# A change to a kernel

A Trainium2 kernel in raw Bass. Each change is traced through the code before it is run; then its result is given, and at the end why.

## The inputs

From the reference program:

~~~python
kernel_name = 'mk_early_fusion_embed_d1_tok_img768_r4_3b362c'
~~~

The reference program's inputs, by name, type and shape:

~~~text
x: float32 [8, 3, 128, 128]
x_txt: int32 [8, 128]
itok_BS_0_4999: int32 [8, 128]
mask_BS_i0_1: int32 [8, 128]
pos_BS: int32 [8, 128]
L0_tok_patch_w: float32 [192, 3, 16, 16]
L0_tok_patch_b: float32 [192]
L0_tok_ln_g: float32 [192]
L0_tok_ln_b: float32 [192]
L0_tok_qkv_w: float32 [192, 576]
L0_tok_qkv_b: float32 [576]
L0_tok_proj_w: float32 [192, 192]
L0_tok_proj_b: float32 [192]
L0_tok_ff1_w: float32 [192, 768]
L0_tok_ff1_b: float32 [768]
L0_tok_ff2_w: float32 [768, 192]
L0_tok_ff2_b: float32 [192]
L0_txt_word_table: float32 [30522, 192]
L0_txt_domain_table: float32 [1250, 128]
L0_txt_pos_table: float32 [128, 192]
L0_txt_type_table: float32 [2, 192]
L0_txt_proj_w: float32 [192, 128]
L0_txt_proj_b: float32 [192]
L0_txt_ln_gamma: float32 [192]
L0_txt_ln_beta: float32 [192]
L0_attn_ln1_g: float32 [192]
L0_attn_ln1_b: float32 [192]
L0_attn_attn_qkv_w: float32 [192, 576]
L0_attn_attn_qkv_b: float32 [576]
L0_attn_attn_proj_w: float32 [192, 192]
L0_attn_attn_proj_b: float32 [192]
L0_attn_ssm_qkv_w: float32 [192, 576]
L0_attn_ssm_qkv_b: float32 [576]
L0_attn_ssm_out_w: float32 [192, 192]
L0_attn_ssm_out_b: float32 [192]
L0_attn_ssm_ln_g: float32 [192]
L0_attn_ssm_ln_b: float32 [192]
L0_attn_out_w: float32 [192, 192]
L0_attn_out_b: float32 [192]
L0_attn_mlp_w1: float32 [192, 768]
L0_attn_mlp_b1: float32 [768]
L0_attn_mlp_w2: float32 [768, 192]
L0_attn_mlp_b2: float32 [192]
L0_attn_lnm_g: float32 [192]
L0_attn_lnm_b: float32 [192]
L0_ffn_gate_w: float32 [16, 192]
L0_ffn_shared_wg: float32 [2, 192, 768]
L0_ffn_shared_wu: float32 [2, 192, 768]
L0_ffn_shared_wd: float32 [2, 768, 192]
L0_ffn_wg: float32 [16, 192, 768]
L0_ffn_wu: float32 [16, 192, 768]
L0_ffn_wd: float32 [16, 768, 192]
~~~

## The kernel

This version passes the check below. Parts that the changes do not touch are left out, as marked.

~~~python
import numpy as np
import concourse.bass as bass
from concourse import mybir
from contextlib import ExitStack
F32 = mybir.dt.float32
I32 = mybir.dt.int32
U32 = mybir.dt.uint32
ALU = mybir.AluOpType
ACT = mybir.ActivationFunctionType
AX = mybir.AxisListType
B = 8
IMG = 64
TXT = 128
L = IMG + TXT
D = 192
KC = 2
DC = D // KC
FF = 768
FM = FF // 128
NH, DH = 12, 16
HG = NH // 4
NI = B * IMG
IT = NI // 128
PAIRS = B // 2
PT = 2 * L
TP = PT // 128
NT = PAIRS * TP
NTOK = B * L
QC = L // 2
E_R, E_S = 16, 2
NE = E_R + E_S
TOPK = 2
RT = (TOPK * NTOK + E_R * 127) // 128
# ... lines 34 to 47 left out
for _name, _n in [("patch_b", D), ("tok_v_b", D), ("tok_ff2_b", D), ("txt_proj_b", D), ("v_b", 2 * D),
# ... lines 49 to 52 left out
def build(nc, a, out):
    ctx = ExitStack()
    with ctx:
# ... lines 56 to 59 left out
        ident = sb("ident", [128, 128])
        ones = sb("ones", [1, 512])
# ... lines 62 to 77 left out
        minus_half = sb("minus_half", [128, 4])
# ... lines 79 to 82 left out
        h_sb = sb("h_sb", [128, IT + B + 2, D])
# ... lines 84 to 87 left out
        earlier = sb("earlier", [128, 128])
        ones_sq = sb("ones_sq", [128, 128])
        steps = sb("steps", [128, NT])
        tile_no = sb("tile_no", [1, RT])
        st = sb("st", [128, TP, 6])
        mv = sb("mv", [128, 4, 2])
        ve = sb("ve", [128, 4])
        rs = sb("rs", [128, 4])
        PS = ctx.enter_context(nc.psum_tensor("PS", [128, 8, 512], F32))
# ... lines 97 to 99 left out
        ld_txt = sem("ld_txt")
        ld_attn = sem("ld_attn")
        ld_moe = sem("ld_moe")
        ld_idx = sem("ld_idx")
        gathered = [sem(f"gathered{b}") for b in range(B)]
# ... lines 105 to 107 left out
        names = """patch_mm a_ve a_rs a_z a_zT a_xg a_x a_ff1 a_h a_ff2 a_y a_mm a_q a_k a_vmm a_v a_s a_sub a_exp
            a_pT a_ptc a_o a_on a_oT a_at a_pj a_x1 a_hmm h_img
            t_tp t_dT t_dc t_pm t_ve t_rs t_z t_g h_txt
# ... lines 111 to 117 left out
        S = {n: sem(n) for n in names}
# ... lines 119 to 128 left out
        w_txt = tb("w_txt", [128, D])
        pe_tab = tb("pe_tab", [DC, KC, IMG])
        gam_txt = tb("gam_txt", [128, D])
        bet_txt = tb("bet_txt", [128, D])
        patches = tb("patches", [128, FM, NI])
        zA = tb("zA", [128, IT, D])
# ... lines 135 to 139 left out
        tv = tb("tv", [IMG, B, NH, DH + 1])
        pA = tb("pA", [128, 2, NH, IMG])
        mxA = tb("mxA", [128, NH])
        ptA = tb("ptA", [IMG, NH, 128])
        rcA = tb("rcA", [128, NH])
        oA = tb("oA", [128, IT, NH, DH])
        aTA = tb("aTA", [DC, KC, NI])
        ids = tb("ids", [128, 4, B], I32)
        words = tb("words", [128, B, D])
        types = tb("types", [128, B, D])
        poss = tb("poss", [128, B, D])
        dom = tb("dom", [128, B, 128])
        domT = tb("domT", [128, 2, 128])
        zT_ = tb("z_txt", [128, 2, D])
        mvT = tb("mvT", [128, B, 2])
        veT = tb("veT", [128, B])
        rsT = tb("rsT", [128, B])
        stT = tb("stT", [128, 6])
# ... lines 158 to 192 left out
        before = tb3("before", [128, NT, E_R])
# ... lines 194 to 198 left out
        base = tb3("base", [128, E_R])
# ... lines 200 to 219 left out
        def row(name, n=D):
            return rows[0:1, ROWS[name]:ROWS[name] + n]
# ... lines 222 to 229 left out
                rounds = (RT - first - last) // 2
                with eng.Fori(0, rounds) as r:
                    for k in range(2):
                        i = first + k
                        tile(r * 2 + i, r + i // 2, i % 2)
                for i in range(first + 2 * rounds, RT):
                    tile(i, i // 2, i % 2)
            return outer
        block = ctx.enter_context(nc.Block())
        @block.sync
        def _(sp):
            for dst, name in ((w_patch, "w_patch"), (patches, "patches")):
# ... lines 242 to 252 stand in the diff
                sp.dma_start(dst[:, :, :], a[name]).then_inc(ld_attn, 16)
# ... lines 254 to 264 stand in the diff
                sp.dma_start(w_sgu[:, e, 0, :, :], a["shared_wg"][e]).then_inc(ld_moe, 16)
                sp.dma_start(w_sgu[:, e, 1, :, :], a["shared_wu"][e]).then_inc(ld_moe, 16)
                sp.dma_start(w_sdn[:, e, :, :], a["shared_wd"][e]).then_inc(ld_moe, 16)
            sp.wait_ge(S["d_slot"], 1)
            sp.wait_ge(S["scattered"], 16 * TOPK * NT)
            def load(i, n, j):
                static = isinstance(i, int)
                if not static or i >= 2:
                    sp.wait_ge(S["r_u"], i - 1)
                at = slice(i, i + 1) if static else bass.ds(i, 1)
                e = sp.value_load(expert[0:1, at], min_val=0, max_val=E_R - 1)
                for k, name in enumerate(("wg", "wu")):
                    sp.dma_start(w_rgu[:, j, k, :, :], a[name][bass.ds(e, 1)].rearrange("o p c n -> p (o c) n")).then_inc(S[f"r_w{j}"], 16)
                if not static or i >= 2:
                    sp.wait_ge(S["r_xT"], i - 1)
                sp.dma_start(xs[:, j:j + 1, :], x_tiles[at].rearrange("o p d -> p o d")).then_inc(S[f"r_x{j}"], 16)
            in_order(load)(sp, 2, 1)
            for s in range(3):
                sp.wait_ge(S["final"], 4 * (s + 1))
                for t in range(4 * s, 4 * s + 4):
                    p, t = divmod(t, TP)
                    if t == 0:
                        for k in range(2):
                            sp.dma_start(out[2 * p + k, 0:IMG, :], acc[IMG * k:IMG * k + IMG, TP * p, :]).then_inc(stored, 16)
                    else:
                        sp.dma_start(out[2 * p + t - 1, IMG:L, :], acc[:, TP * p + t, :]).then_inc(stored, 16)
            sp.wait_ge(stored, 16 * 2 * B)
        @block.gpsimd
        def _(pool):
            pool.memset(ones[:, :], 1.0).then_inc(set_up, 1)
            pool.memset(minus_half[:, :], -0.5).then_inc(set_up, 1)
            pool.wait_ge(set_up, 2)
            pool.memset(zeros[:, :], 0.0)
            pool.memset(ones_sq[:, :], 1.0)
            pool.memset(h_sb[:, IT + B:IT + B + 2, :], 0.0)
            pool.memset(tv[:, :, :, DH:DH + 1], 1.0).then_inc(set_up, 1)
            pool.dma_start(ids[:, :, :], a["ids"]).then_inc(ld_idx, 16)
            pool.wait_ge(ld_idx, 16)
            for b in range(B):
                for j, (dst, table) in enumerate(((words, "word_table"), (types, "type_table"), (poss, "pos_table"),
                                                  (dom, "domain_table"))):
# ... lines 306 to 325 stand in the diff
            pool.memset(va[:, :, :, :, DH:DH + 1], 1.0)
            pool.memset(va[:, :, :, :, DH + 1:HS], 0.0).then_inc(set_up, 1)
            pool.memset(sm[:, :, :, :], NEG).then_inc(set_up, 1)
            pool.memset(tiny[:, :], 1e-4).then_inc(set_up, 1)
            def deviations(v, r, n):
                pool.wait_ge(S[v], n + 1)
                pool.tensor_tensor(rs[:, 0:TP], ve[:, 0:TP], minus_half[:, 0:TP], ALU.pow).then_inc(S[r], 1)
            def fetch_pair(n):
                pool.tensor_copy(hp[:, 0:1, :], h_sb[:, n:n + 1, :] if isinstance(n, int) else h_sb[:, bass.ds(n, 1), :]
                                 ).then_inc(S["b_hp"], 1)
                pool.tensor_copy(hp[:, 1:3, :], h_sb[:, IT:IT + 2, :] if isinstance(n, int) else h_sb[:, bass.ds(n * 2 + IT, 2), :]
                                 ).then_inc(S["b_hp"], 1)
# ... lines 338 to 341 left out
            with pool.Fori(0, PAIRS) as it:
                n = 0
                for g in range(HG):
                    for ty in (2, 3):
                        pool.wait_ge(S["b_e"], it * (2 * HG) + (n + 1))
                        pool.tensor_tensor(carrier_p[:, :], minus_half[:, 0:1], minus_half[:, 1:2], ALU.add)
# ... lines 348 to 350 left out
                        pool.tensor_tensor(qk[:, ty, g, :], qk[:, ty, g, :], ee[:, ty - 2, :], ALU.add).then_inc(S["b_phi"], 1)
# ... lines 352 to 354 left out
                def scale_group(n):
# ... lines 356 to 358 left out
                    pool.tensor_tensor(aoT[:, :, g, IMG * bb:IMG * bb + IMG], o[:, :, 0:IMG], d[:, :, 0:IMG], ALU.mult)
                    pool.tensor_tensor(aoT[:, :, g, 128 + TXT * bb:128 + TXT * bb + TXT], o[:, :, IMG:L], d[:, :, IMG:L],
                                       ALU.mult).then_inc(S["b_ao"], 1)
                for u in range(2 * NH):
# ... lines 363 to 365 left out
                    pool.tensor_tensor(qx[:, u % 2, :, :], qk[:, 0:3:2, h // 4, L * bb:L * bb + L],
                                       head_rows[:, h % 4:h % 4 + 1].rearrange("p (a b) -> p a b", a=1).broadcast_to([128, 2, L]),
                                       ALU.mult).then_inc(S["b_qx"], 1)
# ... lines 369 to 374 left out
                pool.tensor_tensor(hx[:, :, :], hp[:, :, :], x2[:, :, :], ALU.add).then_inc(S["c_hx"], 1)
# ... lines 376 to 390 left out
            in_order(store)(pool, 1, 0)
            pool.wait_ge(S["r_st0"], 16 * ((RT + 1) // 2))
            pool.wait_ge(S["r_st1"], 16 * (RT // 2))
            for t in range(NT):
                for k in range(TOPK):
                    pool.indirect_dma_start(yg[k][:, t, :], None, y_slots,
                                            bass.IndirectOffsetOnAxis(ap=slot[:, k, t:t + 1].bitcast(U32), axis=0)
                                            ).then_inc(S[f"fetched{t // 4}"], 16)
        @block.scalar
        def _(act):
            act.wait_ge(ld_const, 48)
            act.wait_ge(S["a_zT"], IT)
# ... lines 403 to 416 stand in the diff
            for w in range(B):
# ... lines 418 to 423 stand in the diff
                act.wait_ge(S["a_pT"], i + 1)
                if i >= 1:
# ... lines 426 to 443 stand in the diff
                for c in range(KC):
                    seq = xnT[:, c, :].rearrange("p (b s) -> p b s", b=2)
                    for lo, hi, src in ((0, IMG, PS[0:DC, c, 0:128]), (IMG, L, PS[0:DC, c, 128:PT])):
                        act.activation(seq[:, :, lo:hi], src.rearrange("p (b s) -> p b s", b=2), ACT.Identity,
                                       bias=col("ln1_b", c, DC), scale=col("ln1_g", c, DC)).then_inc(S["b_xn"], 1)
                for g in range(HG):
                    act.wait_ge(S["b_mm"], it * (4 * HG) + (4 * g + 2))
                    act.activation(qk[:, 1, g, :], PS[:, 1, 0:PT], ACT.Identity, bias=col("k_b", g)).then_inc(S["b_k"], 1)
                    for ty, bias in ((2, "q2_b"), (3, "k2_b")):
                        act.wait_ge(S["b_r"], it * (2 * HG) + (2 * g + ty - 1))
                        if g >= 1:
                            act.wait_ge(S["b_phi"], it * (2 * HG) + (2 * (g - 1) + ty - 1))
                        act.activation(ee[:, ty - 2, :], PS[:, ty, 0:PT], ACT.Exp, bias=col(bias, g)).then_inc(S["b_e"], 1)
                for k in range(4):
                    act.wait_ge(S["b_vmm"], it * 4 + (k + 1))
                    act.activation(va[:, k, :, :, 0:DH].rearrange("p t h e -> p (t h) e"),
                                   PS[0:QC, 4 + k % 2, 0:2 * D].rearrange("p (h e) -> p h e", e=DH), ACT.Copy
                                   ).then_inc(S["b_v"], 1)
                def weights_out(u):
# ... lines 463 to 465 left out
                    act.activation(pts[:, u % 2, :], PS[0:QC, 3, 0:2 * L], ACT.Copy).then_inc(S["b_ptc"], 1)
                def group_out(n):
# ... lines 468 to 470 left out
                    act.activation(o_raw[:, n % 2, :], PS[:, 5 + n % HG, 0:2 * L], ACT.Copy).then_inc(S["b_oc"], 1)
# ... lines 472 to 484 left out
                def gain(done, ready, dst, g_name, b_name, bank):
                    act.wait_ge(S[ready], it * TP + TP)
                    for c in range(KC):
                        act.activation(dst[:, c, :], PS[0:DC, bank + c, 0:PT], ACT.Identity, bias=col(b_name, c, DC),
# ... lines 489 to 495 left out
                act.activation(x3T[:, :, bass.ds(it * PT, PT)], PS[0:DC, 0:KC, 0:PT], ACT.Copy).then_inc(S["c_x3s"], 1)
# ... lines 497 to 508 left out
            def tokens_out(i, j):
                act.wait_ge(S["r_xT"], i + 1)
                act.activation(xt[:, j, :, :], PS[0:DC, 6 + j, 0:KC * 128].rearrange("p (c t) -> p c t", c=KC), ACT.Copy
                               ).then_inc(S["r_xe"], 1)
            def results_out(i, n, j):
# ... lines 514 to 516 left out
                act.activation(ys[:, j, :], PS[:, 4 + j, 0:D], ACT.Copy).then_inc(S["r_ye"], 1)
# ... lines 518 to 533 left out
        def _(dve):
# ... lines 535 to 537 left out
            def link(ins, alone=False):
                links[0] += 1
                ins.then_inc(vs, 1)
                dve.wait_ge(vs, links[1] + links[0])
                if alone:
                    carry()
            def statistics(src, k, eps, s, m, v):
                link(dve.bn_stats(s, src), True)
                link(dve.bn_aggr(m[:, k, :], s))
                return dve.tensor_scalar(v[:, k:k + 1], m[:, k, 1:2], eps, None, ALU.add)
            dve.wait_ge(ld_const, 48)
            dve.tensor_scalar(phi_b[:, :], cols[:, COLS["q2_b"]:COLS["q2_b"] + 2 * HG], 1e-4, None, ALU.add)
            for i in range(IT):
                dve.wait_ge(S["patch_mm"], i + 1)
                statistics(PS[:, i, 0:D], i, 1e-5, st[:, 0, :], mv, ve).then_inc(S["a_ve"], 1)
            for i in range(IT):
                dve.wait_ge(S["a_rs"], i + 1)
                dve.tensor_scalar(zA[:, i, :], PS[:, i, 0:D], mv[:, i, 0:1], rs[:, i:i + 1], ALU.subtract, ALU.mult
                                  ).then_inc(S["a_z"], 1)
            dve.wait_ge(ld_tok, 7 * 16)
            for c in range(KC):
# ... lines 559 to 573 stand in the diff
                if i >= 2:
                    dve.wait_ge(S["a_pT"], i - 1)
# ... lines 576 to 583 stand in the diff
                                  ).then_inc(S["a_on"], 1)
            for c in range(KC):
# ... lines 586 to 602 stand in the diff
                for t in range(TP):
                    if arrive is not None:
                        link(arrive(t), True)
                    ins = dve.bn_stats(st[:, t, :], src(t))
                link(ins, True)
                for t in range(TP):
                    ins = dve.bn_aggr(mv[:, t, :], st[:, t, :])
                link(ins)
                dve.tensor_scalar(ve[:, 0:TP], mv[:, 0:TP, 1], 1e-5, None, ALU.add).then_inc(S[v], 1)
                dve.wait_ge(S[r], n + 1)
                for t in range(TP):
                    dve.tensor_scalar(dst(t), src(t), mv[:, t, 0:1], rs[:, t:t + 1], ALU.subtract, ALU.mult
# ... lines 615 to 622 left out
            with dve.Fori(0, PAIRS) as it:
                links[0], links[1] = 0, it * LINKS_PER_PAIR + straight
                for g in range(HG):
                    dve.wait_ge(S["b_mm"], it * (4 * HG) + (4 * g + 1))
                    dve.tensor_scalar(qk[:, 0, g, :], PS[:, 0, 0:PT], col("q_b", g), DH ** -0.5, ALU.add, ALU.mult
                                      ).then_inc(S["b_q"], 1)
                    for ty in (2, 3):
                        dve.wait_ge(S["b_mm"], it * (4 * HG) + (4 * g + ty + 1))
                        dve.tensor_scalar(qk[:, ty, g, :], PS[:, ty, 0:PT], phi_b[:, HG * (ty - 2) + g:HG * (ty - 2) + g + 1], 1e-4,
                                          ALU.add, ALU.max
# ... lines 633 to 641 left out
                for u in range(2 * NH):
# ... lines 643 to 650 left out
                    dve.reduce_max(nm[:, u % 2, :], sm[:, u % 2, :, :], AX.X, negate=True).then_inc(S["b_nm"], 1)
# ... lines 652 to 654 left out
                    dve.tensor_tensor(lin[:, u % 2, :], PS[0:QC, 2, 0:L + QC], causal[:, :], ALU.mult
# ... lines 656 to 663 left out
                for c in range(KC):
                    dve.wait_ge(S["c_pj"], it * KC + (c + 1))
                    dve.wait_ge(S["c_sl"], it * KC + (c + 1))
                    dve.scalar_tensor_tensor(uT[:, c, :], PS[0:DC, 6 + c, 0:PT], col("attn_proj_b", c, DC), slT[:, c, :],
                                             ALU.add, ALU.add).then_inc(S["c_u"], 1)
                def x2_tile(t):
                    dve.wait_ge(S["c_mm"], it * TP + (t + 1))
                    return dve.tensor_tensor(x2[:, t, :], PS[:, t, 0:D], xl[:, t, :], ALU.add)
# ... lines 672 to 674 left out
                def h2_tile(t):
                    dve.wait_ge(S["c_ff2"], it * TP + (t + 1))
                    return dve.tensor_tensor(acc[:, bass.ds(it * TP + t, 1), :], PS[:, 4 + t:5 + t, 0:D], hx[:, t:t + 1, :], ALU.add)
# ... lines 678 to 683 left out
            def over(v):
                return v.rearrange("p (t o) -> p t o", o=1).broadcast_to([128, NT, E_R])
            logits = PS[:, 2, 0:NT * E_R].rearrange("p (t e) -> p t e", e=E_R)
            link(dve.reduce_max(r1[:, 0, :], logits, AX.X))
            dve.tensor_tensor(lg[:, :, :], logits, over(r1[:, 0, :]), ALU.subtract).then_inc(S["c_ls"], 1)
            dve.wait_ge(S["c_ex"], 1)
            link(dve.reduce_sum(r1[:, 1, :], lg[:, :, :], AX.X))
            link(dve.reciprocal(r1[:, 1, :], r1[:, 1, :]))
            link(dve.tensor_tensor(lg[:, :, :], lg[:, :, :], over(r1[:, 1, :]), ALU.mult))
            for k in range(TOPK):
                top, first, hot = r1[:, 2 + k, :], r1[:, 0, :], chosen[:, k, :, :]
                link(dve.reduce_max(top, lg[:, :, :], AX.X))
                link(dve.tensor_tensor(hot, lg[:, :, :], over(top), ALU.is_equal))
                link(dve.tensor_tensor(hot, hot, rank[:, :, :], ALU.mult))
                link(dve.reduce_max(first, hot, AX.X))
                link(dve.tensor_tensor(hot, rank[:, :, :], over(first), ALU.is_equal))
                if k == 0:
                    link(dve.scalar_tensor_tensor(lg[:, :, :], hot, -2.0, lg[:, :, :], ALU.mult, ALU.add))
            link(dve.tensor_tensor(r1[:, 0, :], r1[:, 2, :], r1[:, 3, :], ALU.add))
            link(dve.tensor_scalar(r1[:, 0, :], r1[:, 0, :], 1e-8, None, ALU.add))
            link(dve.reciprocal(r1[:, 0, :], r1[:, 0, :]))
            for k in range(TOPK):
                dve.tensor_tensor(weight[:, k, :], r1[:, 2 + k, :], r1[:, 0, :], ALU.mult).then_inc(S["c_cw"], 1)
            dve.wait_ge(ld_moe, 16 * (3 + 3 * E_S))
            dve.tensor_tensor(mask[:, :, :], chosen[:, 0, :, :], chosen[:, 1, :, :], ALU.add).then_inc(S["d_m"], 1)
            dve.memset(ones_e[:, :], 1.0)
            link(dve.memset(before[:, 0, :], 0.0))
            dve.wait_ge(S["d_cnt"], 2)
            in_tile = PS[:, 5, 0:NT * E_R].rearrange("p (t e) -> p t e", e=E_R)
            for t in range(NT):
                dst = before[:, t + 1, :] if t + 1 < NT else count[:, :]
                link(dve.tensor_tensor(dst, before[:, t, :], in_tile[:, t, :], ALU.add))
            def per_expert(v, n):
                return v.rearrange("p (e o) -> p e o", o=1).broadcast_to([v.shape[0], E_R, n])
            def to_all(v, n):
                return v.rearrange("p (o e) -> p o e", o=1).broadcast_to([v.shape[0], n, v.shape[1]])
            link(dve.tensor_tensor(beyond[:, :, :], per_expert(count[:, :], NT), to_all(steps[:, :], E_R), ALU.is_gt))
            link(dve.reduce_sum(tiles_of[:, :], beyond[:, :, :], AX.X))
            link(dve.tensor_tensor_scan(ends[:, :], ones_e[:, :], tiles_of[:, :], 0.0, ALU.mult, ALU.add))
            link(dve.tensor_tensor(base[:, :], ends[:, :], tiles_of[:, :], ALU.subtract))
            link(dve.tensor_scalar(base[:, :], base[:, :], 128.0, None, ALU.mult))
            rank_in = PS[:, 4, 0:NT * E_R].rearrange("p (t e) -> p t e", e=E_R)
            link(dve.tensor_tensor(at_slot[:, :, :], rank_in, before[:, :, :], ALU.add))
            link(dve.tensor_tensor(at_slot[:, :, :], at_slot[:, :, :], to_all(base[:, :], NT), ALU.add))
            for k in range(TOPK):
                link(dve.tensor_tensor(pick[:, :, :], at_slot[:, :, :], chosen[:, k, :, :], ALU.mult))
                link(dve.reduce_sum(slot_f[:, k, :], pick[:, :, :], AX.X))
            link(dve.tensor_copy(slot[:, :, :], slot_f[:, :, :]))
            link(dve.tensor_tensor(passed[:, :, :], to_all(ends[0:1, :], RT),
                                   tile_no[:, :].rearrange("p (i o) -> p i o", o=1).broadcast_to([1, RT, E_R]), ALU.is_le))
            link(dve.reduce_sum(expert_f[:, :], passed[:, :, :], AX.X))
            link(dve.tensor_scalar(expert_f[:, :], expert_f[:, :], float(E_R - 1), None, ALU.min))
# ... lines 736 to 738 left out
            def shared(e):
                with dve.Fori(0, 3) as s:
                    for m in range(FM):
                        n = e * 3 * FM + m
                        dve.wait_ge(S["e_sg"], s * FM + (n + 1))
                        dve.tensor_tensor(gu[:, m, :], sg[:, m % 2, :], PS[:, 2 + m % 2, :], ALU.mult).then_inc(S["e_gu"], 1)
                    for t in range(4):
                        dve.wait_ge(S["e_dn"], s * 4 + (12 * e + t + 1))
                        res = acc[:, bass.ds(s * 4 + t, 1), :]
                        dve.scalar_tensor_tensor(res, PS[:, 4 + t:5 + t, 0:D], 1.0 / E_S, res, ALU.mult, ALU.add
                                                 ).then_inc(S["e_acc"], 1)
            def routed_sum(s):
                dve.wait_ge(S[f"fetched{s}"], 16 * TOPK * 4)
                dve.wait_ge(S["e_acc"], 4 + NT + 4 * (s + 1))
                for t in range(4 * s, 4 * s + 4):
                    for k in range(TOPK):
                        ins = dve.scalar_tensor_tensor(acc[:, t, :], yg[k][:, t, :], weight[:, k, t:t + 1], acc[:, t, :],
                                                       ALU.mult, ALU.add)
                        if k == 0:
                            link(ins)
                    ins.then_inc(S["final"], 1)
            shared(0)
            def hidden(i, n, j):
                dve.wait_ge(S["r_sg"], i + 1)
                dve.wait_ge(S["r_u"], i + 1)
                dve.tensor_tensor(rh[:, j, :], rsg[:, j, :], PS[:, 2:4, :].rearrange("p a b -> p (a b)")[:, 0:FF], ALU.mult
# ... lines 765 to 770 left out
        def _(pe):
            def accumulate(dst, pairs):
                for k, (lhs, rhs) in enumerate(pairs):
                    mm = pe.matmul(dst, lhs, rhs, start=(k == 0), stop=(k == len(pairs) - 1))
                return mm
            pe.wait_ge(ld_patch, 32)
            pe.wait_ge(ld_const, 48)
            pe.wait_ge(set_up, 3)
            for i in range(IT):
                accumulate(PS[:, i, 0:D], [(patches[:, j, 128 * i:128 * i + 128], w_patch[:, j, :]) for j in range(FM)]
                           + [(ones[:, 0:128], row("patch_b"))]).then_inc(S["patch_mm"], 1)
            for i in range(IT):
                pe.wait_ge(S["a_z"], i + 1)
                for c in range(KC):
# ... lines 785 to 802 stand in the diff
                    j = 2 * g + (w is w_tk)
                    if g == 2:
# ... lines 805 to 810 stand in the diff
                accumulate(PS[0:IMG, 6 + w % 2, 0:D],
                           [(y1T[:, c, IMG * w:IMG * w + IMG], w_tv[:, c, :]) for c in range(KC)]
                           + [(ones[:, 0:IMG], row("tok_v_b"))]).then_inc(S["a_vmm"], 1)
            def img_scores(i):
                if i >= 1:
# ... lines 816 to 827 stand in the diff
            pe.wait_ge(S["a_v"], B)
            for i in range(IT):
                if i + 1 < IT:
                    img_scores(i + 1)
                pe.wait_ge(S["a_exp"], i + 1)
                if i >= 1:
                    pe.wait_ge(S["a_ptc"], i)
                for k in range(NH):
# ... lines 836 to 855 stand in the diff
                           ).then_inc(S["a_pj"], 1)
            pe.wait_ge(S["a_x1"], KC)
            tok_up(y1T, FM, 2)
            pe.wait_ge(S["a_h"], 2 * FM)
            for i in range(IT):
                if i >= 2:
                    pe.wait_ge(S["h_img"], i - 1)
                at = slice(128 * i, 128 * i + 128)
                dst = PS[:, 6 + i % 2, :]
                for k, (lhs, rhs) in enumerate([(h1T[:, m, at], w_tff2[:, m, :]) for m in range(FM)]
                                               + [(ones[:, 0:128], row("tok_ff2_b"))]):
                    pe.matmul(dst[:, 0:D], lhs, rhs, start=(k == 0), stop=False)
# ... lines 868 to 884 stand in the diff
                def turned(z, ready, done, bank):
                    for t in range(TP):
                        pe.wait_ge(S[ready], it * TP + (t + 1))
                        for c in range(KC):
                            mm = pe.transpose(PS[0:DC, bank + c, 128 * t:128 * t + 128], z(t)[:, DC * c:DC * c + DC], ident[:, :])
                        mm.then_inc(S[done], 1)
                turned(lambda t: zn[:, t, :], "b_z", "b_zT", 0)
                pe.wait_ge(S["b_xn"], it * 4 + 4)
                for g in range(HG):
                    for ty in range(4):
                        if g >= 1:
                            if ty == 0:
# ... lines 897 to 902 left out
                        accumulate(PS[:, ty, 0:PT], [(w_qk[:, ty, c, 128 * g:128 * g + 128], xnT[:, c, :]) for c in range(KC)]
                                   ).then_inc(S["b_mm"], 1)
                for k in range(4):
                    if k >= 2:
                        pe.wait_ge(S["b_v"], it * 4 + (k - 1))
                    accumulate(PS[0:QC, 4 + k % 2, 0:2 * D],
                               [(xnT[:, c, QC * k:QC * k + QC], w_v[:, c, :]) for c in range(KC)]
                               + [(ones[:, 0:QC], row("v_b", 2 * D))]).then_inc(S["b_vmm"], 1)
# ... lines 911 to 915 left out
                def scores(u):
# ... lines 917 to 921 left out
                    for q in range(2):
                        mm = pe.matmul(PS[0:QC, u % 2, L * q:L * q + L], qx[:, u % 2, 0, QC * q:QC * q + QC],
                                       qk[:, 1, g, seq:seq + L], start=True, stop=True)
                    mm.then_inc(S["b_s"], 1)
                    if u >= 1:
                        pe.wait_ge(S["b_lin"], it * (2 * NH) + u)
                    for k in range(2):
                        mm = pe.matmul(PS[0:QC, 2, L * k:L * k + L - QC * k], qk[:, 3, g, seq + QC * k:seq + QC * k + QC],
                                       qx[:, u % 2, 1, QC * k:L], start=True, stop=True)
                    mm.then_inc(S["b_att"], 1)
                def turn(u):
# ... lines 933 to 935 left out
                    for k in range(2):
                        for q in range(2):
                            mm = pe.transpose(PS[0:QC, 3, L * k + QC * q:L * k + QC * q + QC],
                                              pb[:, u % 2, q, QC * k:QC * k + QC], ident[0:QC, 0:QC])
                    mm.then_inc(S["b_pT"], 1)
                def values(u):
# ... lines 942 to 950 left out
                    for k in range(2):
                        mm = pe.matmul(o[:, L + QC * k:2 * L], va[:, 2 * bb + k, 1, h, :], lin[:, u % 2, L * k:L * k + L - QC * k],
                                       start=(k == 0), stop=(k == 1))
                    mm.then_inc(S["b_o"], 1)
                def denominators(n):
# ... lines 956 to 959 left out
                    pe.matmul(PS[:, 4, L:2 * L], tiny[:, :], ones[:, 0:L], start=False, stop=True).then_inc(S["b_dn"], 1)
# ... lines 961 to 973 left out
                for t in range(TP):
                    accumulate(PS[:, t, 0:D], [(aoT[:, 1, g, tiles[t]], w_sout[:, g, :]) for g in range(HG)]
                               + [(ones[:, 0:128], row("ssm_out_b"))]).then_inc(S["c_so"], 1)
                for c in range(KC):
                    accumulate(PS[0:DC, 6 + c, 0:PT], [(w_aproj[:, g, DC * c:DC * c + DC], aoT[:, 0, g, :]) for g in range(HG)]
# ... lines 979 to 981 left out
                for t in range(TP):
                    accumulate(PS[:, t, 0:D], [(uT[:, c, tiles[t]], w_out[:, c, :]) for c in range(KC)]
                               + [(ones[:, 0:128], row("out_b"))]).then_inc(S["c_mm"], 1)
                turned(lambda t: z[:, t, :], "c_z2", "c_z2T", 4)
                pe.wait_ge(S["c_m"], it * KC + KC)
                for m in range(FM):
                    if m >= 4:
                        pe.wait_ge(S["c_h"], it * FM + (m - 3))
                    accumulate(PS[:, m % 4, 0:PT], [(w_m1[:, c, 128 * m:128 * m + 128], mT[:, c, :]) for c in range(KC)]
                               ).then_inc(S["c_ff1"], 1)
                pe.wait_ge(S["c_h"], it * FM + FM)
                for t in range(TP):
                    accumulate(PS[:, 4 + t, 0:D], [(hT[:, m, tiles[t]], w_m2[:, m, :]) for m in range(FM)]
                               + [(ones[:, 0:128], row("mlp_b2"))]).then_inc(S["c_ff2"], 1)
                turned(lambda t: z[:, t, :], "c_x3", "c_x3T", 0)
                pe.wait_ge(S["c_x3s"], it + 1)
            for t in range(NT):
                mm = accumulate(PS[:, 2, E_R * t:E_R * t + E_R],
                                [(x3T[:, c, 128 * t:128 * t + 128], w_gate[:, c, :]) for c in range(KC)])
            mm.then_inc(S["c_lg"], 1)
            pe.wait_ge(ld_moe, 16 * (3 + 3 * E_S))
            pe.wait_ge(S["d_m"], 1)
            for k, w in enumerate((earlier, ones_sq)):
# ... lines 1005 to 1007 left out
            def shared(e):
                with pe.Fori(0, 3) as s:
                    x = x3T[:, :, bass.ds(s * 512, 512)]
                    for m in range(FM):
                        n = e * 3 * FM + m
                        pe.wait_ge(S["e_gu"], s * FM + (n + 1))
                        for k in range(2):
                            mm = accumulate(PS[:, 2 * k + m % 2, :],
                                            [(w_sgu[:, e, k, c, 128 * m:128 * m + 128], x[:, c, :]) for c in range(KC)])
                        mm.then_inc(S["e_up"], 1)
                    pe.wait_ge(S["e_gu"], s * FM + ((e * 3 + 1) * FM + 2))
                    for t in range(4):
                        pe.wait_ge(S["e_acc"], s * 4 + (12 * e + t + 1))
                        accumulate(PS[:, 4 + t, 0:D], [(gu[:, m, 128 * t:128 * t + 128], w_sdn[:, e, m, :]) for m in range(FM)]
# ... lines 1022 to 1025 left out
            def turn_tokens(n, j):
                pe.wait_ge(S[f"r_x{j}"], n * 16 + 16)
                for c in range(KC):
                    mm = pe.transpose(PS[0:DC, 6 + j, 128 * c:128 * c + 128], xs[:, j, DC * c:DC * c + DC], ident[:, :])
                mm.then_inc(S["r_xT"], 1)
            def down(i, n, j):
# ... lines 1032 to 1034 left out
                accumulate(PS[:, 4 + j, 0:D], [(rh[:, j, 128 * m:128 * m + 128], w_rdn[:, j, m, :]) for m in range(FM)]
                           ).then_inc(S["r_y"], 1)
            turn_tokens(0, 0)
            def up(i, n, j):
# ... lines 1039 to 1041 left out
                for k, (done, read) in enumerate((("r_g", "r_sg"), ("r_u", "r_h"))):
                    if not static or i >= 1:
                        pe.wait_ge(S[read], i)
                    for m in range(FM):
                        mm = accumulate(PS[:, 2 * k + m // 4, 128 * (m % 4):128 * (m % 4) + 128],
                                        [(w_rgu[:, j, k, c, 128 * m:128 * m + 128], xt[:, j, c, :]) for c in range(KC)])
                    mm.then_inc(S[done], 1)
# ... lines 1049 to 1056 left out
def layout(i):
# ... lines 1058 to 1069 left out
    x = i["x"].reshape(B, 3, 8, 16, 8, 16).transpose(1, 3, 5, 0, 2, 4).reshape(FF, NI)
# ... lines 1071 to 1079 left out
    a["w_txt"] = np.ascontiguousarray(i["L0_txt_proj_w"].T)
    a["gam_txt"] = np.ascontiguousarray(np.broadcast_to(i["L0_txt_ln_gamma"], (128, D)))
    a["bet_txt"] = np.ascontiguousarray(np.broadcast_to(i["L0_txt_ln_beta"], (128, D)))
# ... lines 1083 to 1100 left out
    r = {"patch_b": i["L0_tok_patch_b"], "tok_v_b": tb[2 * D:], "tok_ff2_b": i["L0_tok_ff2_b"], "txt_proj_b": i["L0_txt_proj_b"],
# ... lines 1102 to 1111 left out
    a["ident"] = np.eye(128, dtype=f)
    a["earlier"] = np.triu(np.ones((128, 128), f), 1)
    a["steps"] = np.ascontiguousarray(np.broadcast_to(np.arange(NT, dtype=f) * f(128), (128, NT)))
    sums = (np.arange(128) // HS) * HS + DH
# ... lines 1116 to 1118 left out
    a["tile_no"] = np.arange(RT, dtype=f)[None]
# ... lines 1120 to 1124 left out
    a["rank"] = np.ascontiguousarray(np.broadcast_to(np.arange(E_R, 0, -1, dtype=f), (128, NT, E_R)))
    ang = np.arange(IMG, dtype=f)[:, None] / np.power(f(10000.0), f(2.0) * np.arange(D // 2, dtype=f)[None] / f(D))
    pe = np.zeros((IMG, D), f)
# ... lines 1128 to 1130 left out
def kernel(**inputs):
# ... lines 1132 to 1137 left out
    out = nc.dram_tensor("out_h", (B, L, D), F32, kind="ExternalOutput").ap()
# ... lines 1139 to 1141 left out
~~~

## The check

Each version is built for the chip and then run in the instruction-level simulator with its race detector on. The run must end, and the outputs must be finite and agree with the reference within bounds. A version can fail by a data race, a semaphore race, a deadlock, NaN or inf, wrong values, a read of memory that it has not written, or a refusal by the build. The simulator fills memory that was never written with NaN and refuses most reads of bytes that still belong to an earlier tile.

## Change 1, to the kernel above

~~~diff
--- before.py
+++ after.py
@@ -242,11 +242,11 @@
                 sp.dma_start(dst[:, :, :], a[name]).then_inc(ld_patch, 16)
             for dst, name in ((ident, "ident"), (cols, "cols"), (rows, "rows")):
                 sp.dma_start(dst[:, :], a[name]).then_inc(ld_const, 16)
+            for dst, name in ((w_txt, "w_txt"), (gam_txt, "gam_txt"), (bet_txt, "bet_txt")):
+                sp.dma_start(dst[:, :], a[name]).then_inc(ld_txt, 16)
             for dst, name in ((pe_tab, "pe_tab"), (w_tff1, "w_tff1"), (w_tff2, "w_tff2"), (w_tq, "w_tq"),
                               (w_tk, "w_tk"), (w_tv, "w_tv"), (w_tproj, "w_tproj")):
                 sp.dma_start(dst[:, :, :], a[name]).then_inc(ld_tok, 16)
-            for dst, name in ((w_txt, "w_txt"), (gam_txt, "gam_txt"), (bet_txt, "bet_txt")):
-                sp.dma_start(dst[:, :], a[name]).then_inc(ld_txt, 16)
             sp.dma_start(w_qk[:, :, :, :], a["w_qk"]).then_inc(ld_attn, 16)
             for dst, name in ((keep, "keep"), (rank, "rank"), (w_v, "w_v"), (w_aproj, "w_aproj"), (w_sout, "w_sout"),
                               (w_out, "w_out"), (w_m1, "w_m1"), (w_m2, "w_m2"), (w_gate, "w_gate")):
@@ -254,11 +254,11 @@
             sp.dma_start(causal[:, :], a["causal"]).then_inc(ld_attn, 16)
             for dst, name in ((pick_sum, "pick_sum"), (head_rows, "head_rows")):
                 sp.dma_start(dst[:, :], a[name]).then_inc(ld_attn, 16)
+            for dst, name in ((earlier, "earlier"), (steps, "steps"), (tile_no, "tile_no")):
+                sp.dma_start(dst[:, :], a[name]).then_inc(ld_moe, 16)
             sp.wait_ge(set_up, 3)
             sp.dma_start(x_slots.rearrange("(i p) d -> p i d", p=128),
                          zeros[:, :].rearrange("p (o d) -> p o d", o=1).broadcast_to([128, RT, D])).then_inc(S["zeroed"], 16)
-            for dst, name in ((earlier, "earlier"), (steps, "steps"), (tile_no, "tile_no")):
-                sp.dma_start(dst[:, :], a[name]).then_inc(ld_moe, 16)
             sp.wait_ge(S["h_img"], IT)
             sp.wait_ge(S["h_txt"], B)
             for e in range(E_S):
@@ -306,20 +306,25 @@
                     pool.indirect_dma_start(dst[:, b, :], None, a[table],
                                             bass.IndirectOffsetOnAxis(ap=ids[:, j, b:b + 1].bitcast(U32), axis=0)
                                             ).then_inc(gathered[b], 16)
-            for i in range(IT):
-                pool.wait_ge(S["a_ve"], i + 1)
-                pool.tensor_tensor(rs[:, i:i + 1], ve[:, i:i + 1], minus_half[:, 0:1], ALU.pow).then_inc(S["a_rs"], 1)
+                if b == 3:
+                    for i in range(IT):
+                        pool.wait_ge(S["a_ve"], i + 1)
+                        pool.tensor_tensor(rs[:, i:i + 1], ve[:, i:i + 1], minus_half[:, 0:1], ALU.pow).then_inc(S["a_rs"], 1)
             for b in range(B):
                 pool.wait_ge(gathered[b], 64)
                 pool.tensor_tensor(types[:, b, :], types[:, b, :], poss[:, b, :], ALU.add).then_inc(S["t_tp"], 1)
             pool.wait_ge(ld_txt, 48)
-            for b in range(B):
-                pool.wait_ge(S["t_ve"], b + 1)
-                pool.tensor_tensor(rsT[:, b:b + 1], veT[:, b:b + 1], minus_half[:, 0:1], ALU.pow).then_inc(S["t_rs"], 1)
+            def text_gain(b):
                 pool.wait_ge(S["t_z"], b + 1)
                 pool.tensor_tensor(zT_[:, b % 2, :], zT_[:, b % 2, :], gam_txt[:, :], ALU.mult).then_inc(S["t_g"], 1)
                 pool.wait_ge(S["t_g"], b + 1)
                 pool.tensor_tensor(h_sb[:, IT + b, :], zT_[:, b % 2, :], bet_txt[:, :], ALU.add).then_inc(S["h_txt"], 1)
+            for b in range(B):
+                pool.wait_ge(S["t_ve"], b + 1)
+                pool.tensor_tensor(rsT[:, b:b + 1], veT[:, b:b + 1], minus_half[:, 0:1], ALU.pow).then_inc(S["t_rs"], 1)
+                if b >= 1:
+                    text_gain(b - 1)
+            text_gain(B - 1)
             pool.wait_ge(S["h_img"], IT)
             pool.wait_ge(S["h_txt"], B)
             pool.wait_ge(ld_attn, 13 * 16)
@@ -403,14 +408,23 @@
             for c in range(KC):
                 act.activation(xT[:, c, :], PS[0:DC, 4 + c, :], ACT.Identity, bias=col("tok_ln_b", c, DC),
                                scale=col("tok_ln_g", c, DC)).then_inc(S["a_xg"], 1)
+            def domain_out(b):
+                act.wait_ge(S["t_dT"], b + 1)
+                if b >= 2:
+                    act.wait_ge(S["t_pm"], b - 1)
+                act.activation(domT[:, b % 2, :], PS[:, 6, 0:128], ACT.Copy).then_inc(S["t_dc"], 1)
             def gelu_tanh(base):
                 for m in range(FM):
                     bank = m % 4 if base == 0 else 2 + m % 4
                     act.wait_ge(S["a_ff1"], base + m + 1)
                     act.activation(h1T[:, m, :], PS[:, bank, :], ACT.Gelu_apprx_tanh, bias=col("tok_ff1_b", m)
                                    ).then_inc(S["a_h"], 1)
+                    if base == 0:
+                        domain_out(m)
             gelu_tanh(0)
             for g in range(HG):
+                if g <= 1:
+                    domain_out(FM + g)
                 j = 2 * g + 1
                 act.wait_ge(S["a_mm"], j + 1)
                 act.activation(tk[:, g, :], PS[:, j % 4, :], ACT.Identity, bias=col("tok_k_b", g)).then_inc(S["a_k"], 1)
@@ -418,6 +432,10 @@
                 act.wait_ge(S["a_vmm"], w + 1)
                 act.activation(tv[:, w, :, 0:DH], PS[0:IMG, 6 + w % 2, 0:D].rearrange("p (h e) -> p h e", e=DH),
                                ACT.Copy).then_inc(S["a_v"], 1)
+            def outputs_out(i):
+                act.wait_ge(S["a_oT"], i + 1)
+                act.activation(aTA[:, :, 128 * i:128 * i + 128], PS[0:DC, 7, 256:512].rearrange("p (c t) -> p c t", c=KC),
+                               ACT.Copy).then_inc(S["a_at"], 1)
             for i in range(IT):
                 act.wait_ge(S["a_sub"], i + 1)
                 act.activation(pA[:, i % 2, :, :], pA[:, i % 2, :, :], ACT.Exp).then_inc(S["a_exp"], 1)
@@ -426,18 +444,13 @@
                     act.wait_ge(S["a_o"], i)
                 act.activation(ptA[:, :, :].rearrange("p h q -> p (h q)"),
                                PS[0:IMG, 4:7, :].rearrange("p a b -> p (a b)"), ACT.Copy).then_inc(S["a_ptc"], 1)
-                act.wait_ge(S["a_oT"], i + 1)
-                act.activation(aTA[:, :, 128 * i:128 * i + 128], PS[0:DC, 7, 256:512].rearrange("p (c t) -> p c t", c=KC),
-                               ACT.Copy).then_inc(S["a_at"], 1)
+                if i >= 1:
+                    outputs_out(i - 1)
+            outputs_out(IT - 1)
             gelu_tanh(FM)
             for i in range(IT):
                 act.wait_ge(S["a_hmm"], i + 1)
                 act.activation(h_sb[:, i, :], PS[:, 6 + i % 2, 0:D], ACT.Copy).then_inc(S["h_img"], 1)
-            for b in range(B):
-                act.wait_ge(S["t_dT"], b + 1)
-                if b >= 2:
-                    act.wait_ge(S["t_pm"], b - 1)
-                act.activation(domT[:, b % 2, :], PS[:, b % 2, 0:128], ACT.Copy).then_inc(S["t_dc"], 1)
             act.wait_ge(set_up, 6)
             with act.Fori(0, PAIRS) as it:
                 act.wait_ge(S["b_zT"], it * TP + TP)
@@ -559,15 +572,33 @@
                 dve.wait_ge(S["a_xg"], c + 1)
                 v = xT[:, c, :].rearrange("p (b s) -> p b s", s=IMG)
                 dve.tensor_tensor(v, v, pe_tab[:, c:c + 1, :].broadcast_to([DC, B, IMG]), ALU.add).then_inc(S["a_x"], 1)
+            def text_sum(b):
+                dve.wait_ge(S["t_pm"], b + 1)
+                link(dve.tensor_tensor(words[:, b, :], PS[:, 7, 0:D], words[:, b, :], ALU.add))
+                dve.wait_ge(S["t_tp"], b + 1)
+                link(dve.tensor_tensor(words[:, b, :], words[:, b, :], types[:, b, :], ALU.add))
+                statistics(words[:, b, :], b, 1e-12, stT[:, :], mvT, veT).then_inc(S["t_ve"], 1)
+                if b >= 1:
+                    text_norm(b - 1)
+            def text_norm(b):
+                dve.wait_ge(S["t_rs"], b + 1)
+                if b >= 2:
+                    dve.wait_ge(S["h_txt"], b - 1)
+                dve.tensor_scalar(zT_[:, b % 2, :], words[:, b, :], mvT[:, b, 0:1], rsT[:, b:b + 1], ALU.subtract, ALU.mult
+                                  ).then_inc(S["t_z"], 1)
+            for b in range(FM - 1):
+                text_sum(b)
             for c in range(KC):
                 dve.wait_ge(S["a_ff2"], c + 1)
                 dve.tensor_scalar(y1T[:, c, :], PS[0:DC, 4 + c, :], col("tok_ff2_b", c, DC), None, ALU.add
                                   ).then_inc(S["a_y"], 1)
             for g in range(HG):
+                text_sum(FM - 1 + g)
                 dve.wait_ge(S["a_mm"], 2 * g + 1)
                 dve.tensor_scalar(tq[:, g, :], PS[:, (2 * g) % 4, :], col("tok_q_b", g), DH ** -0.5, ALU.add, ALU.mult
                                   ).then_inc(S["a_q"], 1)
-            for i in range(IT):
+            text_norm(B - 1)
+            def less_maximum(i):
                 dve.wait_ge(S["a_s"], i + 1)
                 sc = PS[:, 0:4, 0:HG * IMG].rearrange("p r (g k) -> p r g k", k=IMG)
                 link(dve.reduce_max(mxA[:, :].rearrange("p (r g) -> p r g", r=4), sc, AX.X))
@@ -576,8 +607,15 @@
                 dve.tensor_tensor(pA[:, i % 2, :, :].rearrange("p (r g) k -> p r g k", r=4), sc,
                                   mxA[:, :].rearrange("p (r g o) -> p r g o", r=4, o=1).broadcast_to([128, 4, HG, IMG]),
                                   ALU.subtract).then_inc(S["a_sub"], 1)
+            less_maximum(0)
+            for i in range(IT):
+                if i + 1 < IT:
+                    dve.wait_ge(S["a_sub"], i + 1)
+                    less_maximum(i + 1)
                 dve.wait_ge(S["a_o"], i + 1)
                 o = PS[:, 7, 0:NH * (DH + 1)].rearrange("p (h e) -> p h e", e=DH + 1)
+                if i >= 1:
+                    dve.wait_ge(S["a_on"], i)
                 link(dve.reciprocal(rcA[:, :].rearrange("p (h o) -> p h o", o=1), o[:, :, DH:DH + 1]))
                 dve.tensor_tensor(oA[:, i, :, :], o[:, :, 0:DH],
                                   rcA[:, :].rearrange("p (h o) -> p h o", o=1).broadcast_to([128, NH, DH]), ALU.mult
@@ -586,17 +624,6 @@
                 dve.wait_ge(S["a_pj"], c + 1)
                 dve.scalar_tensor_tensor(y1T[:, c, :], PS[0:DC, c, :], col("tok_proj_b", c, DC), xT[:, c, :],
                                          ALU.add, ALU.add).then_inc(S["a_x1"], 1)
-            for b in range(B):
-                dve.wait_ge(S["t_pm"], b + 1)
-                link(dve.tensor_tensor(words[:, b, :], PS[:, 2 + b % 2, 0:D], words[:, b, :], ALU.add))
-                dve.wait_ge(S["t_tp"], b + 1)
-                link(dve.tensor_tensor(words[:, b, :], words[:, b, :], types[:, b, :], ALU.add))
-                statistics(words[:, b, :], b, 1e-12, stT[:, :], mvT, veT).then_inc(S["t_ve"], 1)
-                dve.wait_ge(S["t_rs"], b + 1)
-                if b >= 2:
-                    dve.wait_ge(S["h_txt"], b - 1)
-                dve.tensor_scalar(zT_[:, b % 2, :], words[:, b, :], mvT[:, b, 0:1], rsT[:, b:b + 1], ALU.subtract, ALU.mult
-                                  ).then_inc(S["t_z"], 1)
             dve.wait_ge(set_up, 6)
             dve.wait_ge(ld_attn, 13 * 16)
             def norm(src, dst, v, r, done, n, arrive=None):
@@ -785,18 +812,33 @@
                     mm = pe.transpose(PS[0:DC, 4 + c, 128 * i:128 * i + 128], zA[:, i, DC * c:DC * c + DC], ident[:, :])
                 mm.then_inc(S["a_zT"], 1)
             pe.wait_ge(ld_tok, 7 * 16)
+            def text_step(b):
+                if b >= 1:
+                    pe.wait_ge(S["t_dc"], b)
+                    if b >= 2:
+                        pe.wait_ge(S["t_ve"], b - 1)
+                    accumulate(PS[:, 7, 0:D], [(domT[:, (b - 1) % 2, :], w_txt[:, :]), (ones[:, 0:128], row("txt_proj_b"))]
+                               ).then_inc(S["t_pm"], 1)
+                if b < B:
+                    pe.wait_ge(gathered[b], 64)
+                    pe.transpose(PS[:, 6, 0:128], dom[:, b, :], ident[:, :]).then_inc(S["t_dT"], 1)
+            pe.wait_ge(ld_txt, 48)
             def tok_up(src, base, bank0):
                 for m in range(FM):
                     if m >= 4:
                         pe.wait_ge(S["a_h"], base + m - 3)
                     accumulate(PS[:, bank0 + m % 4, :], [(w_tff1[:, c, 128 * m:128 * m + 128], src[:, c, :]) for c in range(KC)]
                                ).then_inc(S["a_ff1"], 1)
+                    if base == 0:
+                        text_step(m)
             pe.wait_ge(S["a_x"], KC)
             tok_up(xT, 0, 0)
             pe.wait_ge(S["a_h"], FM)
             for c in range(KC):
                 accumulate(PS[0:DC, 4 + c, :], [(w_tff2[:, m, DC * c:DC * c + DC], h1T[:, m, :]) for m in range(FM)]
                            ).then_inc(S["a_ff2"], 1)
+                if c == 0:
+                    text_step(FM)
             pe.wait_ge(S["a_y"], KC)
             for g in range(HG):
                 for w, done in ((w_tq, "a_q"), (w_tk, "a_k")):
@@ -805,6 +847,9 @@
                         pe.wait_ge(S[done], 1)
                     accumulate(PS[:, j % 4, :], [(w[:, c, 128 * g:128 * g + 128], y1T[:, c, :]) for c in range(KC)]
                                ).then_inc(S["a_mm"], 1)
+                if g <= 1:
+                    text_step(FM + 1 + g)
+            pe.wait_ge(S["t_ve"], B)
             for w in range(B):
                 if w >= 2:
                     pe.wait_ge(S["a_v"], w - 1)
@@ -816,12 +861,18 @@
                     pe.wait_ge(S["a_sub"], i)
                 for w in range(2):
                     at = 128 * i + IMG * w
-                    for g in range(HG):
-                        for r in range(4):
+                    for r in range(4):
+                        for g in range(HG):
                             mm = pe.matmul(PS[IMG * w:IMG * w + IMG, r, IMG * g:IMG * g + IMG],
                                            tq[32 * r:32 * r + DH, g, at:at + IMG], tk[32 * r:32 * r + DH, g, at:at + IMG],
                                            start=True, stop=True)
                 mm.then_inc(S["a_s"], 1)
+            def img_turn_outputs(i):
+                pe.wait_ge(S["a_on"], i + 1)
+                for c in range(KC):
+                    mm = pe.transpose(PS[0:DC, 7, 256 + 128 * c:384 + 128 * c],
+                                      oA[:, i, 6 * c:6 * c + 6, :].rearrange("p h e -> p (h e)"), ident[:, :])
+                mm.then_inc(S["a_oT"], 1)
             pe.wait_ge(S["a_q"], HG)
             pe.wait_ge(S["a_k"], HG)
             img_scores(0)
@@ -836,20 +887,17 @@
                     mm = pe.transpose(PS[0:IMG, 4 + k // 4, 128 * (k % 4):128 * (k % 4) + 128], pA[:, i % 2, k, :],
                                       ident[:, :])
                 mm.then_inc(S["a_pT"], 1)
+                if i >= 1:
+                    img_turn_outputs(i - 1)
+                    pe.wait_ge(S["a_at"], i)
                 pe.wait_ge(S["a_ptc"], i + 1)
-                if i >= 1:
-                    pe.wait_ge(S["a_at"], i)
                 for w in range(2):
                     for k in range(NH):
                         h = 4 * (k % HG) + k // HG
                         mm = pe.matmul(PS[IMG * w:IMG * w + IMG, 7, (DH + 1) * h:(DH + 1) * (h + 1)],
                                        ptA[:, k, IMG * w:IMG * w + IMG], tv[:, 2 * i + w, h, :], start=True, stop=True)
                 mm.then_inc(S["a_o"], 1)
-                pe.wait_ge(S["a_on"], i + 1)
-                for c in range(KC):
-                    mm = pe.transpose(PS[0:DC, 7, 256 + 128 * c:384 + 128 * c],
-                                      oA[:, i, 6 * c:6 * c + 6, :].rearrange("p h e -> p (h e)"), ident[:, :])
-                mm.then_inc(S["a_oT"], 1)
+            img_turn_outputs(IT - 1)
             pe.wait_ge(S["a_at"], IT)
             for c in range(KC):
                 accumulate(PS[0:DC, c, :], [(w_tproj[:, k, DC * c:DC * c + DC], aTA[:, k, :]) for k in range(KC)]
@@ -868,17 +916,6 @@
                 for c in range(KC):
                     mm = pe.matmul(dst[:, DC * c:DC * c + DC], y1T[:, c, at], ident[0:DC, 0:DC], start=False, stop=(c == KC - 1))
                 mm.then_inc(S["a_hmm"], 1)
-            pe.wait_ge(ld_txt, 48)
-            for b in range(B):
-                pe.wait_ge(gathered[b], 64)
-                if b >= 2:
-                    pe.wait_ge(S["t_dc"], b - 1)
-                pe.transpose(PS[:, b % 2, 0:128], dom[:, b, :], ident[:, :]).then_inc(S["t_dT"], 1)
-                pe.wait_ge(S["t_dc"], b + 1)
-                if b >= 2:
-                    pe.wait_ge(S["t_ve"], b - 1)
-                accumulate(PS[:, 2 + b % 2, 0:D], [(domT[:, b % 2, :], w_txt[:, :]), (ones[:, 0:128], row("txt_proj_b"))]
-                           ).then_inc(S["t_pm"], 1)
             pe.wait_ge(set_up, 6)
             pe.wait_ge(ld_attn, 13 * 16)
             with pe.Fori(0, PAIRS) as it:
~~~

### Trace

1. Hunks in the diff's order.
   - SP: `w_txt`, `gam_txt`, `bet_txt` (`ld_txt`) move ahead of the `ld_tok` loads; `earlier`, `steps`, `tile_no` (`ld_moe`) move ahead of `set_up` 3.
   - Pool: the `a_rs` pow loop moves to after the gathers of `b == 3`; `text_gain` runs one trip late.
   - ACT: `domain_out` reads bank 6 and is interleaved with `gelu_tanh(0)` and the `tk` loop; `outputs_out` runs one trip late.
   - DVE: `text_sum` reads bank 7, `text_norm` lags by one; `less_maximum` runs one trip ahead, with new waits on `a_sub` and `a_on`.
   - PE: `text_step` uses banks 6 and 7; `ld_txt` 48 and `t_ve` 8 waits are added; the score loop becomes r outer, g inner; `img_turn_outputs` runs one trip late; the old text block and its waits go.

2. SP totals. `ld_txt` stays 3×16 = 48 and `ld_moe` stays 16×(3+3·2). `earlier`, `steps` and `tile_no` are `sb` tensors written only by these loads, so an earlier load meets no earlier owner. Waits ask for full totals, as the Trainium skill's DMA page requires (only the full increment means landed).

3. Text call counts. FM = 6, so PE runs `text_step(0..5)` in `tok_up`, `text_step(6)` at c = 0 of ff2, then 7 and 8 at g = 0 and 1: eight transposes and eight projections. ACT runs `domain_out(0..5)`, then 6 and 7. DVE runs `text_sum(0..4)`, then 5, 6, 7 over HG = 3. `text_norm` runs 0..6 inside `text_sum` and 7 after. Every counter ends at 8.

4. Are banks 6 and 7 guarded?
   - In `text_step(b)`, `pe.wait_ge(S["t_dc"], b)` means ACT has read the transpose of b-1 from bank 6 before transpose b overwrites it.
   - Projection b-1 overwrites bank 7 after `t_ve` ≥ b-1, signalled by `text_sum(b-2)`, whose bank 7 read is linked before that. For b = 2 that is `t_ve` 1; for b = 8, `t_ve` 7.
   - ACT overwrites `domT[:, b % 2, :]` after `t_pm` ≥ b-1, which is projection b-2, the previous user of the slot.
   - The other work of that time uses banks 0..3 and 4..5. ACT on bank 6 and DVE on bank 7 are different banks, so the PSUM page's collision rule is not met.

5. Entry to `a_vmm`, which uses `6 + w % 2`. Bank 6 was read by `domain_out(7)`, and `text_step(8)` waited `t_dc` 8. Bank 7 was last read in `text_sum(7)`; the added `pe.wait_ge(S["t_ve"], B)` covers it.

6. Can the text interleave deadlock? First trip: PE issues up 0 and transpose 0; ACT does gelu 0 and copies. At m = 1 PE projects 0 and transposes 1. Middle, m = 4: `a_h` 1 is met; `text_step(4)` needs `t_dc` 4, `t_ve` 3 and `gathered[4]`. `t_ve` 3 comes from `text_sum(2)`, which needs `t_pm` 3 and `t_tp` 3. Pool reaches `t_tp` after the gathers and the `a_ve` waits, and those need only the patch matmuls. `gathered[4]` is issued after the pow loop, which has the same condition.
   Late: `text_sum(4)` needs `t_pm` 5 from `text_step(5)`, issued before PE waits `a_h` 6. PE's `a_y` wait needs DVE past `text_norm(3)`, which asks `t_rs` 4 and `h_txt` 2. `text_sum(5)` at g = 0 needs `t_pm` 6, already issued by `text_step(6)`. `text_sum(6)` needs `text_step(7)`, issued after j = 0, 1, which wait on nothing new. `text_sum(7)` needs `text_step(8)`; that needs `t_ve` 7 and `t_dc` 8, both reachable. At g = 2 PE waits `a_q` 1 and `a_k` 1, from g = 0. No cycle appears.

7. Pool against DVE on `zT_`. Pool trip b signals `t_rs` b+1 and then waits `t_z` b, produced by `text_norm(b-1)` inside `text_sum(b)`, which needed only `t_rs` b. `text_norm(b)` waits `h_txt` b-1, which is `text_gain(b-2)`, finishing the same slot; that runs in pool trip b-1, after `t_ve` b. For b = 7: `h_txt` 6, from trip 6. Ordered both ways.

8. Text data on DVE. Is `words` read before its gather? The first add precedes the `t_tp` wait, but `t_pm` b+1 follows PE's `gathered[b]` ≥ 64, which covers all four tables. `words`, `mvT` and `stT` are linked between dependent instructions, and `rsT` comes through `t_rs`. The link total is still four per text.

9. `less_maximum`. `mxA` for i+1 could overwrite what the subtraction of i reads; `dve.wait_ge(S["a_sub"], i + 1)` closes it. `pA[i % 2]` is rewritten after `a_pT` ≥ i-1, the transpose of i-2. `rcA` is rewritten after `a_on` ≥ i. The DVE page warns that same-engine order alone is not enough for a read after a write; for these overwrites the waits supply the order.

10. Image pipeline by hand. Trip 0: `img_scores(1)` waits `a_sub` 1, then pT(0), `a_ptc` 1, values(0), `a_o` 1. DVE does `less_maximum(1)` after `a_s` 2, then output 0. Trip 1: `img_scores(2)` waits `a_sub` 2; pT(1) is issued, then turn(0) after `a_on` 1; then `a_at` 1 and `a_ptc` 2. ACT copies ptA(1) after `a_o` 1, then runs `outputs_out(0)`; both inputs were already issued. Last: `less_maximum(3)` needs `a_s` 4 from PE trip 2's start and `a_pT` 2. Turn(3) and `outputs_out(3)` drain. No cycle.

11. Bank 7 holds o (204 columns) and the turned outputs (256..511). Turn(i-1) follows `a_on` i, so DVE's read is over; values(i) follows `a_at` i, so ACT's is over. The two readers never share it with a writer. Values(0) follows `a_v` 8.

12. Score order. Row tile 32r writes only bank r, so different row tiles keep different banks; each matmul is its own start/stop group, so cleared bits destroy no sum. The order change is harmless.

13. Removed tail. Phase b's banks 0..5 follow `a_x1` and `a_h` 12. Banks 6 and 7 are last read at `h_img`, which Pool awaits before `fetch_pair`. The lines joining `b_hp` to `b_z` are left out, but `turned` waits `b_z`. `w_sgu` still waits `h_img` and `h_txt`, and the last text reads precede `h_txt`.

14. Forecast: no fault found. The riskiest new access is the `a_vmm` write into banks 6 and 7 behind the text work, closed by `pe.wait_ge(S["t_ve"], B)` together with `t_dc` 8. A pass is expected.

Verdict before the run: it passes the check (chance of passing: 91 in 100).

### Result

The version passed the check.

## Why change 1 passed

A near version failed with a data race:

~~~text
PsumBankConflict: PSUM bank conflict (core 0): PE WRITE(PS) and the earlier PE WRITE(PS) both use PSUM bank 0, partitions 0-31, and nothing orders them: the earlier instruction is PE instruction #123 and engine PE is only synchronized with PE instructions through #114. PSUM collision: two Tensor Engine matmuls from different row tiles (stationary operands at SBUF partitions 0 and 32, tiling mode 32x64) write the same PSUM bank quadrant (partitions 0-63 and 0-63) without ordering. The PE array runs different row tiles of one tiling mode concurrently; on trn2 this is NRT error 1004 (PSUM_COLLISION) at 4 or more fp32 columns per matmul and silently wrong sums at 1-2 columns.
[cut]
~~~

From that version to this one:

~~~diff
--- before.py
+++ after.py
@@ -601,10 +601,10 @@
             def less_maximum(i):
                 dve.wait_ge(S["a_s"], i + 1)
-                sc = PS[:, 2 * (i % 2):2 * (i % 2) + 2, 0:6 * IMG].rearrange("p a (r k) -> p a r k", k=IMG)
-                link(dve.reduce_max(mxA[:, :].rearrange("p (a r) -> p a r", a=2), sc, AX.X))
+                sc = PS[:, 0:4, 0:HG * IMG].rearrange("p r (g k) -> p r g k", k=IMG)
+                link(dve.reduce_max(mxA[:, :].rearrange("p (r g) -> p r g", r=4), sc, AX.X))
                 if i >= 2:
                     dve.wait_ge(S["a_pT"], i - 1)
-                dve.tensor_tensor(pA[:, i % 2, :, :].rearrange("p (a r) k -> p a r k", a=2), sc,
-                                  mxA[:, :].rearrange("p (a r o) -> p a r o", a=2, o=1).broadcast_to([128, 2, 6, IMG]),
+                dve.tensor_tensor(pA[:, i % 2, :, :].rearrange("p (r g) k -> p r g k", r=4), sc,
+                                  mxA[:, :].rearrange("p (r g o) -> p r g o", r=4, o=1).broadcast_to([128, 4, HG, IMG]),
                                   ALU.subtract).then_inc(S["a_sub"], 1)
             less_maximum(0)
@@ -858,12 +858,11 @@
                            + [(ones[:, 0:IMG], row("tok_v_b"))]).then_inc(S["a_vmm"], 1)
             def img_scores(i):
-                if i >= 2:
-                    pe.wait_ge(S["a_sub"], i - 1)
+                if i >= 1:
+                    pe.wait_ge(S["a_sub"], i)
                 for w in range(2):
                     at = 128 * i + IMG * w
                     for r in range(4):
                         for g in range(HG):
-                            k = HG * r + g
-                            mm = pe.matmul(PS[IMG * w:IMG * w + IMG, 2 * (i % 2) + k // 6, IMG * (k % 6):IMG * (k % 6) + IMG],
+                            mm = pe.matmul(PS[IMG * w:IMG * w + IMG, r, IMG * g:IMG * g + IMG],
                                            tq[32 * r:32 * r + DH, g, at:at + IMG], tk[32 * r:32 * r + DH, g, at:at + IMG],
                                            start=True, stop=True)
~~~

The change runs the image score subtraction one trip ahead on DVE while interleaving text work, and the near version also double-buffered the score banks, so the place where it could most easily have broken is the bank use in `img_scores`. Stationary operands start at partition `32 * r`, so r names the row tile. The destination `PS[IMG * w:IMG * w + IMG, r, IMG * g:IMG * g + IMG]` gives row tile r bank r alone, in either loop order. `pe.wait_ge(S["a_sub"], i)` holds rewriting until the previous scores are consumed.

The near version wrote bank `2 * (i % 2) + k // 6` with `k = HG * r + g` and HG = 3. There k = 0..2 (r = 0) and k = 3..5 (r = 1) share one bank; r = 2 and 3 share the next. That fits the message: stationary operands at partitions 0 and 32, bank 0, partitions 0-63. The message calls PE #123 the earlier of the two writes, so it is likely an r = 0 matmul, and the write reported against it an r = 1 matmul. PE issue order did not satisfy the checker.

The rule stands both in the message and on the PSUM page of the Trainium skill: different row tiles may not write one bank and quadrant at the same time, and software must keep them apart. The page measured error 1004 or wrong sums on trn2; this kernel on a chip is not run.

The trace in hindsight. The forecast was right. Step 12 decided it: "Row tile 32r writes only bank r" is exactly what the near version lacked. Step 14 nevertheless named the `a_vmm` write as riskiest, and the near version failed elsewhere.

Step 7 is false in "needed only `t_rs` b": `text_norm(b-1)` also waits `h_txt` at b-2 once b-1 is at least 2. That value comes from `text_gain(b-3)` in Pool trip b-2, so the ordering holds.

Step 13 rests partly on left-out lines between `b_hp` and `b_z`. The pass settles, for the simulator, the deadlock doubts of steps 6 and 10.

To carry over. When PE score matmuls are reordered or double-buffered, map each stationary start partition to its PSUM bank and quadrant, and check that two row tiles of one tiling mode never meet in one without a wait or an explicit drain.
